# A change to a kernel

A Trainium2 kernel in raw Bass. Each change is traced through the code before it is run; then its result is given, and at the end why.

## The inputs

The reference program's inputs, by name, type and shape:

~~~text
x: float32 [32, 128, 128]
ctx_1024: float32 [32, 77, 128]
mask_1x1xSxS2_ik0: int32 [1, 1, 128, 77]
L0_xattn_W_q: float32 [128, 128]
L0_xattn_b_q: float32 [128]
L0_xattn_W_k: float32 [128, 128]
L0_xattn_b_k: float32 [128]
L0_xattn_W_v: float32 [128, 128]
L0_xattn_b_v: float32 [128]
L0_xattn_W_o: float32 [128, 128]
L0_xattn_b_o: float32 [128]
L0_ffn_Wp: float32 [128, 128]
L0_ffn_sim_matrix: float32 [8, 128]
L0_ffn_temperature: float32 []
L0_ffn_W1: float32 [8, 128, 512]
L0_ffn_b1: float32 [8, 512]
L0_ffn_W2: float32 [8, 512, 128]
L0_ffn_b2: float32 [8, 128]
~~~

## The kernel

This version passes the check below. Parts that the changes do not touch are left out, as marked.

~~~python
import concourse.bass as bass
from concourse import mybir
from contextlib import ExitStack
import math
def xattn_moe_kernel(nc, x, ctx, mask, w_q, b_q, w_k, b_k, w_v, b_v, w_o, b_o,
                     w_p, sim, temp, w1, b1, w2, b2, out):
    f32, bf16, i32, u32 = mybir.dt.float32, mybir.dt.bfloat16, mybir.dt.int32, mybir.dt.uint32
    ALU, ACT, AX = mybir.AluOpType, mybir.ActivationFunctionType, mybir.AxisListType
    NB, S, D = x.shape
    SK = ctx.shape[1]
    NE, _, F = w1.shape
    H = 16
# ... lines 13 to 15 left out
    NTOK = NB * S
    NP = NB // 2
    TOPK = 2
# ... lines 19 to 28 left out
    PART = NB * 3 // 4
    N_TILES = (NTOK * TOPK + NE * (P - 1)) // P
    FULL_TILES = -(-(PART * S * TOPK - NE * (P - 1)) // P)
    PART_DONE = (PART * S * TOPK + NE * (P - 1)) // P
    PART_TILES = [FULL_TILES, N_TILES - FULL_TILES]
    ROW = 132
    SKIP = 1 << 20
    RING = 2
    FRING = 8
    N_CONSTS = 16
    N_ZEROS = 3
    AHEAD = 3
    DRAINED = 20
# ... lines 42 to 47 stand in the diff
    assert (NE - 1) * FC < 32
    lists = nc.dram_tensor("lists", (NE * REGION, ROW), f32, kind="Internal").ap()
    results = nc.dram_tensor("results", (TOPK * NTOK, D), f32, kind="Internal").ap()
    est = ExitStack()
    with est:
        def sb(name, shape, dt=f32):
            return est.enter_context(nc.sbuf_tensor(name, shape, dt))
        def sem(name):
            return est.enter_context(nc.semaphore(name))
        identf = sb("identf", [P, P])
        identb = sb("identb", [P, P], bf16)
# ... lines 59 to 66 left out
        dests = sb("dests", [P, NB, TOPK], i32)
# ... lines 68 to 122 left out
        x2 = sb("x2", [P, NB, D])
        rows = sb("rows", [P, RING, 2, TOPK, ROW])
# ... lines 125 to 130 left out
        diff = sb("diff", [P, NB])
        ohs = sb("ohs", [P, 2, TOPK, NE])
# ... lines 133 to 135 left out
        prod = sb("prod", [P, 2 * TOPK, NE])
        slots = sb("slots", [P, RING, 2 * TOPK], i32)
# ... lines 138 to 158 left out
        didx = sb("didx", [P, FRING], i32)
# ... lines 160 to 163 left out
        expd = sb("expd", [P, NB])
        den = sb("den", [P, NB])
        p1 = sb("p1", [P, NB])
        p2 = sb("p2", [P, NB])
        xt = sb("xt", [P, FRING, ROW])
        w1c = sb("w1c", [P, 2, F])
        xtT = sb("xtT", [P, 2, P])
        h = sb("h", [P, 2, F])
        hT = sb("hT", [P, 2, F])
        eo = sb("eo", [P, FRING, D])
        CH = 4
# ... lines 175 to 181 stand in the diff
        ps_t = est.enter_context(nc.psum_tensor("ps_t", [P, 2, 512], f32))
        ps_x = est.enter_context(nc.psum_tensor("ps_x", [P, 512], f32))
        ps_o = est.enter_context(nc.psum_tensor("ps_o", [P, 512], f32))
        tabs = [[bank[:, 512 - (n + 1) * PTT:512 - n * PTT] for n in range(3)] for bank in (ps_s[:, 0, :], ps_o)]
        assert HG * SK <= 512 - 3 * PTT
        l_w, l_sim, l_bqk, l_mask, l_rows, l_ffn = (
            sem(n) for n in ("l_w", "l_sim", "l_bqk", "l_mask", "l_rows", "l_ffn"))
        consts, filled, prefilled = sem("consts"), sem("filled"), sem("prefilled")
        wt_done, wt_copied, wpt_copied, simt_copied = (sem(n) for n in ("wt_done", "wt_copied", "wpt_copied", "simt_copied"))
        sim_sqd, sim_inv, sim_dir, simt_done, wgp_done, wgp_copied = (
            sem(n) for n in ("sim_sqd", "sim_inv", "sim_dir", "simt_done", "wgp_done", "wgp_copied"))
        mask_step, mask_ready, bvo_done, bo_ready = sem("mask_step"), sem("mask_ready"), sem("bvo_done"), sem("bo_ready")
        zeroed, itemp, headmask4_ready, bqs_ready = (sem(n) for n in ("zeroed", "itemp", "headmask4_ready", "bqs_ready"))
        x_loaded = [sem(f"x_loaded{r}") for r in range(RING)]
        c_loaded = [sem(f"c_loaded{r}") for r in range(RING)]
        scattered = [sem(f"scattered{r}") for r in range(RING)]
        names = ("bn1 ln1 bn2 ln2 var1 var2 n2_ready rs1 rs2 rn_ready xn_ready xb_ready xT_done xT_ready q_done q_ready cT_done cT_ready k_done k_ready "
                 "kbd_ready v_done v_ready s_done maxA max23 subA sub2 expA exp2 exp3 t0_done t1_done t2_done t3_done "
                 "t0_ready t1_ready t2_ready t3_ready sums_ready rec_ready recx_ready recT_done recT_ready av_done cx_ready "
                 "o_done x2_ready xn2_ready dest_ready xn2T_done xn2T_ready g_done sq_ready dots_ready "
                 "gv_ready top_ready idx_ready diff_ready ohs_ready sel_ready selmid_ready selsum_ready "
                 "rank_done rk_ready prod_ready slot_ready").split()
        E = {n: sem(n) for n in names}
# ... lines 205 to 222 stand in the diff
            assert known(b) or b.min_val >= 0
            if known(b):
                b = min(b, n - 1)
            if not known(b) or b >= 0:
                eng.wait_ge(s, b + 1)
        def after_b(eng, s, b):
            after(eng, s, b, NB)
        def after_tile(eng, s, j):
            after(eng, s, j, N_TILES)
        def settled(eng):
            eng.nop(nofuse=True)
        def after_dma(eng, ring, b, r, n=16):
            assert known(b) or b.min_val >= r
            if not known(b) or b >= 0:
                eng.wait_ge(ring[r], (b - r) * (n // len(ring)) + n)
        def steps(eng, step, first, last, lo, hi, body=RING, between=None):
            n = (hi - lo + 1) // body * body
            for i in range(first, lo + 1):
                if between is not None:
                    between(i)
                if i < lo:
                    step(i, i)
            with eng.Fori(lo, lo + n - body + 1, body) as i0:
                for u in range(body):
                    step(i0 + u, lo + u)
            for i in range(lo + n, last + 1):
                step(i, i)
        def has(i, k, n=NP):
            return not known(i) or 0 <= i + k < n
# ... lines 252 to 255 left out
        def _(sp):
            def step(J, m):
                r = m % RING
                if has(J, 0):
                    after(sp, E["xn_ready"], J - RING)
                    after(sp, E["xb_ready"], J - RING)
                    sp.dma_start(xin[:, r, :, :], (x[2 * J:2 * J + 2, :, :] if known(J) else x[bass.ds(J * 2, 2), :, :]
                                                   ).rearrange("a s d -> s a d")).then_inc(x_loaded[r], 16)
                    after(sp, E["cT_done"], J - RING)
                    sp.dma_start(cin[0:SK, r, :, :], (ctx[2 * J:2 * J + 2, :, :] if known(J) else ctx[bass.ds(J * 2, 2), :, :]
                                                      ).rearrange("a s d -> s a d")).then_inc(c_loaded[r], 16)
            step(0, 0)
            sp.dma_start(wnat[:, 1, :], w_k).then_inc(l_w, 16)
            sp.dma_start(wnat[:, 0, :], w_q).then_inc(l_w, 16)
            sp.dma_start(simn[:, :], sim).then_inc(l_sim, 16)
            sp.dma_start(b1n[:, :], b1.rearrange("e (c f) -> (e c) f", f=P)).then_inc(l_sim, 16)
            sp.dma_start(maski[:, :], mask.rearrange("a b q k -> (a b q) k")).then_inc(l_mask, 16)
            step(1, 1)
            sp.dma_start(w1s[:, :].rearrange("p (e f) -> p e f", e=NE), w1.rearrange("e d f -> d e f")).then_inc(l_ffn, 16)
            sp.dma_start(w2s[:, :].rearrange("p (e c d) -> p e c d", e=NE, c=FC),
                          w2.rearrange("e (c p) d -> p e c d", p=P)).then_inc(l_ffn, 16)
            sp.dma_start(b2s[:, :], b2.rearrange("e d -> (e d)").partition_broadcast(P)).then_inc(l_ffn, 16)
            steps(sp, step, RING, NP - 1, RING, NP - 1)
            sp.wait_ge(filled, 1)
            for e in range(NE):
                sp.dma_start(lists[e * REGION:e * REGION + P, :], fill[:, :]).then_inc(prefilled, 16)
            def rows_are_there(part, batches):
                for r in range(RING):
                    sp.wait_ge(scattered[r], batches // (2 * RING) * 16 * 2 * TOPK)
                sp.wait_ge(rows_ready, part + 1)
            sp.wait_ge(prefilled, 16 * NE)
# ... lines 287 to 294 stand in the diff
            early = PART_TILES[0] // FRING * FRING
            steps(sp, load_tile, 0, early - 1, FRING, early - 1, FRING)
            rows_are_there(1, NB)
            res = results.rearrange("(k c t p) d -> c k p t d", k=TOPK, t=CH, p=P)
            def all_returned(tiles):
                for r in range(FRING):
# ... lines 301 to 307 stand in the diff
            for j in range(late, max(N_TILES, late + PART // CH)):
                if j < N_TILES:
                    load_tile(j, j)
                if j < late + PART // CH:
                    load_results(j - late)
# ... lines 313 to 323 stand in the diff
            nc.gpsimd.memset(identf[:, :], 0.0).then_inc(consts, 1)
            nc.gpsimd.memset(onesb[:, :], 1.0).then_inc(consts, 1)
            nc.gpsimd.memset(headmask[:, :], 1.0).then_inc(consts, 1)
            nc.gpsimd.memset(neghalf[:, :], -0.5).then_inc(consts, 1)
            nc.gpsimd.memset(fill[:, :], 0.0).then_inc(consts, 1)
            nc.gpsimd.memset(selsum[:, 0, 0, :], 0.0).then_inc(consts, 1)
            pool.wait_ge(consts, 6)
            nc.gpsimd.affine_select(out=identf[:, :], in_=identf[:, :], compare_op=ALU.not_equal, fill=1.0, base=0,
                                    pattern=[[-1, P]], channel_multiplier=1).then_inc(consts, 1)
            nc.gpsimd.affine_select(out=headmask[:, :], in_=headmask[:, :], compare_op=ALU.is_ge, fill=0.0, base=0,
                                    pattern=[[-DH, H]], channel_multiplier=1).then_inc(consts, 1)
# ... lines 335 to 342 left out
            nc.gpsimd.iota(starts[:, 2, :, :], [[0, 2], [F, NE]], base=0, channel_multiplier=0,
                           allow_small_or_imprecise_dtypes=True).then_inc(consts, 1)
            nc.gpsimd.iota(list_base[:, :, :], [[0, 2], [REGION, NE]], base=P, channel_multiplier=0,
                           allow_small_or_imprecise_dtypes=True).then_inc(consts, 1)
            nc.gpsimd.iota(iota_p[:, :], [[1, 1]], base=0, channel_multiplier=1,
                           allow_small_or_imprecise_dtypes=True).then_inc(consts, 1)
            nc.gpsimd.iota(dests[:, :, :], [[P, NB], [NTOK, TOPK]], base=0, channel_multiplier=1).then_inc(consts, 1)
            nc.gpsimd.iota(fill[:, D:D + 1].bitcast(i32), [[1, 1]], base=SKIP, channel_multiplier=0).then_inc(filled, 1)
            pool.wait_ge(consts, N_CONSTS)
            pool.dma_start(bo_row[:, :], b_o.partition_broadcast(P)).then_inc(l_rows, 16)
# ... lines 353 to 365 stand in the diff
                r = m % RING
                after_dma(pool, scattered, J - RING, r, 16 * 2 * TOPK)
                settled(pool)
                nc.gpsimd.tensor_copy(rows[:, r, :, :, D:D + 1].rearrange("p s k o -> p (s k o)").bitcast(i32), pair(dests, J)
                                      ).then_inc(E["dest_ready"], 1)
            def similarity():
                pool.wait_ge(sim_sqd, 1)
                nc.gpsimd.tensor_scalar(sim_n2[:, 1:2], sim_n2[:, 0:1], NORM_EPS2, 1.0, ALU.max, ALU.mult).then_inc(sim_inv, 1)
                pool.wait_ge(sim_inv, 1)
                nc.gpsimd.tensor_tensor(sim_n2[:, 2:3], sim_n2[:, 1:2], neghalf[0:NE, :], ALU.pow).then_inc(sim_inv, 1)
                pool.wait_ge(sim_inv, 2)
                pool.wait_ge(itemp, 1)
                nc.gpsimd.tensor_tensor(sim_n2[:, 3:4], sim_n2[:, 2:3], invtemp[0:NE, :], ALU.mult).then_inc(sim_inv, 1)
            def first_power(J, m):
# ... lines 380 to 383 left out
                nc.gpsimd.tensor_scalar(ve1[:, :], mv1[:, r, :, 1], LN_EPS, 1.0, ALU.add, ALU.mult).then_inc(E["var1"], 1)
# ... lines 385 to 387 left out
            def second_power(J, m):
# ... lines 389 to 392 left out
                nc.gpsimd.tensor_scalar(ve2[:, :], mv2[:, r, :, 1], LN_EPS, 1.0, ALU.add, ALU.mult).then_inc(E["var2"], 1)
# ... lines 394 to 396 left out
            def gate_power(J, m):
# ... lines 398 to 401 left out
                nc.gpsimd.tensor_scalar(n2c[:, :], n2[:, r, :], NORM_EPS2, 1.0, ALU.max, ALU.mult).then_inc(E["n2_ready"], 1)
# ... lines 403 to 405 left out
            def first_norm(J, m):
# ... lines 407 to 410 left out
                for s in range(2):
                    last = nc.gpsimd.tensor_scalar(xn[:, s, :], xin[:, r, s, :], mv1[:, r, s, 0:1], rstd1[:, r, s:s + 1],
                                                   ALU.subtract, ALU.mult)
                last.then_inc(E["xn_ready"], 1)
            def residual_start(J, m):
                r = m % 2
                after_dma(pool, x_loaded, J, r)
                nc.gpsimd.tensor_tensor(pair(x2, J).rearrange("p (a n) -> p a n", a=2), xin[:, r, :, :],
                                        bo[:, :].unsqueeze(1).to_broadcast([P, 2, D]), ALU.add).then_inc(E["xb_ready"], 1)
            def keys_by_head(J, m):
                after(pool, E["k_ready"], J)
                after_b(pool, E["s_done"], J * 2 - 3)
                nc.gpsimd.tensor_tensor(kbd[:, m % 2, :, :, :], kT[:, :, :].unsqueeze(2).to_broadcast([P, 2, HG, SK]),
                                        headmask4[:, :].unsqueeze(1).unsqueeze(3).to_broadcast([P, 2, HG, SK]), ALU.mult
                                        ).then_inc(E["kbd_ready"], 1)
            def step(J, m):
# ... lines 427 to 439 left out
                if has(J, -2, NP - 2):
                    scatter(J - 2, m - 2, 1)
                if has(J, -1, NP - 1):
                    gate_power(J - 1, m - 1)
                if has(J, -2, NP - 2):
                    scatter(J - 2, m - 2, 0)
                if has(J, -1, NP - 2):
                    destinations(J - 1, m - 1)
                if has(J, 0):
                    second_power(J, m)
# ... lines 450 to 461 stand in the diff
                nc.gpsimd.indirect_dma_start(results, bass.IndirectOffsetOnAxis(ap=didx[:, r:r + 1], axis=0),
                                             eo[:, r, :], None, bounds_check=TOPK * NTOK - 1, oob_is_err=False
                                             ).then_inc(returned[r], 16)
# ... lines 465 to 484 stand in the diff
                for b in mine:
                    nc.gpsimd.tensor_tensor(x2[:, b, :], ys[:, c, 0, b % CH, :], x2[:, b, :], ALU.add).then_inc(pool_sum1, 1)
                for b in mine:
                    pool.wait_ge(pool_sum1, summed_before(b + 1, True))
                    nc.gpsimd.tensor_tensor(x2[:, b, :], ys[:, c, 1, b % CH, :], x2[:, b, :], ALU.add).then_inc(pool_sum2, 1)
        @block.tensor
        def _(pe):
            pe.wait_ge(l_w, 16 * 5)
            pe.wait_ge(consts, N_CONSTS)
            for n in range(4):
# ... lines 495 to 513 left out
            def scores(J, m, s):
# ... lines 515 to 518 left out
                for g in range(G):
                    rws = slice(g * QR, (g + 1) * QR)
# ... lines 521 to 578 left out
            def turn_context(J, m):
                r = m % 2
                after_dma(pe, c_loaded, J, r)
# ... lines 582 to 607 left out
            def step(J, m):
# ... lines 609 to 621 left out
                if known(J - 1) and J - 1 == PART // 2 + 3:
                    after_b(pe, E["subA"], 2 * (J - 1) - 1)
                    count_rows(PART // 2 - 1, ps_s[:, 0, 512 - NE:512])
# ... lines 625 to 651 left out
                if known(J - 2) and J - 2 == NP - 1:
                    after_b(pe, E["subA"], NB - 1)
# ... lines 654 to 746 left out
            steps(pe, step, 1, 17, 6, 14)
# ... lines 748 to 750 left out
            def tile(j, m):
                if has(j, 2, N_TILES):
                    r, q = m % 2, (m + 2) % FRING
                    after_dma(pe, xt_loaded, j + 2, q)
                    after_tile(pe, FE["xtT_ready"], j)
                    nc.tensor.transpose(ps_u[r][:, 0:P], xt[:, q, 0:D], identf[:, :]).then_inc(FE["xtT_done"], 1)
                if has(j, 1, N_TILES):
                    r = (m + 1) % 2
                    after_tile(pe, FE["xtT_ready"], j + 1)
                    after_tile(pe, FE["w1c_ready"], j + 1)
                    after_tile(pe, FE["h_ready"], j - 1)
# ... lines 762 to 764 left out
                    last.then_inc(FE["up_done"], 1)
                if has(j, -1, N_TILES):
# ... lines 767 to 770 left out
                    after_tile(pe, FE["act_ready"], j - 1)
                    after_tile(pe, FE["eo_ready"], b - 2)
# ... lines 773 to 775 left out
                    last.then_inc(FE["down_done"], 1)
            def between(j):
# ... lines 778 to 787 left out
                elif j == DRAINED - 1:
                    after(pe, E["rk_ready"], NP - 1)
                    count_rows(NP - 1, ps_x[:, 0:NE])
                elif j == DRAINED + 8:
                    after(pe, E["xn2T_ready"], NP - 1)
                    tables(1)
                elif j == DRAINED + 11:
                    pe.wait_ge(tab_ready, 5)
            steps(pe, tile, -2, N_TILES, DRAINED + 11, N_TILES - 3, FRING, between)
        @block.scalar
        def _(act):
# ... lines 799 to 804 left out
            nc.scalar.activation(warm[:, :], neghalf[:, :], ACT.Exp)
# ... lines 806 to 831 left out
            def exp_first(J, s):
                p = pr[:, s, 0:HA, :].rearrange("p h k -> p (h k)")
                after_b(act, E["subA"], J * 2 + s)
                nc.scalar.activation(p, p, ACT.Exp).then_inc(E["expA"], 1)
            def exp_second(J, s):
                p = pr[:, s, HA:HB, :].rearrange("p h k -> p (h k)")
                after_b(act, E["sub2"], J * 2 + s)
                nc.scalar.activation(p, p, ACT.Exp).then_inc(E["exp2"], 1)
            def exp_last(J, m, s):
# ... lines 841 to 846 left out
                for hd in range(HB, H):
                    last = nc.scalar.activation(pr[:, s, hd, :], ps_s[:, 3, (hd - HB) * SK:(hd - HB + 1) * SK], ACT.Exp,
# ... lines 849 to 928 left out
                if has(J, -2, NP - 1):
                    turned(J - 2)
                if has(J, -1):
                    probs_out(J - 1, 1, 2)
                if has(J, -1):
                    sums_out(J - 1)
            act.wait_ge(zeroed, N_ZEROS)
            act.wait_ge(bqs_ready, 1)
            step(-1, -1)
            act.wait_ge(wt_done, 2)
# ... lines 939 to 944 stand in the diff
                r = m % 2
                if has(j, 2, N_TILES):
                    b = j + 2
                    e = act.value_load(tab_w[0:1, b:b + 1] if known(b) else tab_w[0:1, bass.ds(b, 1)],
                                       min_val=0, max_val=(NE - 1) * F)
                    after_tile(act, FE["up_done"], j)
                    settled(act)
                    nc.scalar.activation(w1c[:, r, :], w1s[:, bass.ds(e, F)], ACT.Copy).then_inc(FE["w1c_ready"], 1)
                if has(j, 0, N_TILES):
                    after_tile(act, FE["h_ready"], j)
                    after_tile(act, FE["down_done"], j - 2)
                    nc.scalar.activation(hT[:, r, :], h[:, r, :], ACT.Gelu).then_inc(FE["act_ready"], 1)
            def between(j):
                if j == 4:
                    turned(NP - 1)
                elif j == 8:
                    gated(NP - 1, NP - 1)
                elif j == DRAINED + 11:
# ... lines 963 to 977 stand in the diff
            nc.vector.memset(ones16[:, :], 1.0).then_inc(zeroed, 1)
            nc.vector.memset(rows[:, :, :, :, :], 0.0).then_inc(zeroed, 1)
            dve.wait_ge(zeroed, N_ZEROS)
            dve.wait_ge(consts, N_CONSTS)
            nc.vector.tensor_reduce(headmask4[:, :], headmask[:, :].rearrange("p (g j) -> p j g", g=G), AX.X, ALU.add
                                    ).then_inc(headmask4_ready, 1)
            dve.wait_ge(l_bqk, 16 * 3)
            nc.vector.tensor_scalar(bqs[:, :], bq[:, :], SCALE, None, ALU.mult).then_inc(bqs_ready, 1)
            def bank(n, nb=1):
                return ps_s[:, n:n + nb, 0:HG * SK].rearrange("p n (h k) -> p n h k", k=SK)
# ... lines 988 to 994 left out
            def less_maximum(J, s, n):
# ... lines 996 to 1000 left out
                hd = slice(n * HG, (n + nb) * HG)
                nc.vector.tensor_tensor(pr[:, s, hd, :].rearrange("p (n h) k -> p n h k", h=HG), bank(n, nb),
                                        grouped(mx[:, s, hd]).unsqueeze(3).to_broadcast([P, nb, HG, SK]),
                                        ALU.add).then_inc(E["subA" if n == 0 else "sub2"], 1)
            def sum_most(J, m, s):
                after_b(dve, E["exp2"], J * 2 + s)
                nc.vector.tensor_reduce(sums[:, m % 2, s, 0:HB], pr[:, s, 0:HB, :], AX.X, ALU.add).then_inc(E["sums_ready"], 1)
            def reciprocals(J, m):
                after_b(dve, E["sums_ready"], J * 2 + 1)
                after_b(dve, E["exp3"], J * 2 + 1)
                nc.vector.reciprocal(rec[:, :], sums[:, m % 2, :, :].rearrange("p s h -> p (s h)")).then_inc(E["rec_ready"], 1)
# ... lines 1012 to 1016 left out
            def context(J):
# ... lines 1018 to 1020 left out
                nc.vector.tensor_tensor(cxT[:, :], ps_o[:, 0:256], recT[:, :], ALU.mult).then_inc(E["cx_ready"], 1)
            def residual(J):
                after(dve, E["o_done"], J)
                after(dve, E["xb_ready"], J)
                nc.vector.tensor_tensor(pair(x2, J), ps_o[:, 256:512], pair(x2, J), ALU.add).then_inc(E["x2_ready"], 1)
            def at(ap, b):
                return ap[:, b, :] if known(b) else ap[:, bass.ds(b, 1), :].rearrange("p a n -> p (a n)")
            def second_stats(J):
# ... lines 1029 to 1031 left out
                for s in range(2):
                    last = nc.vector.bn_stats(st2[:, s, :], at(x2, J * 2 + s))
# ... lines 1034 to 1041 left out
            def first_stats(J, m):
                after_dma(dve, x_loaded, J, m % RING)
# ... lines 1044 to 1055 left out
            def second_norm(J, m):
# ... lines 1057 to 1059 left out
                after_dma(dve, scattered, J - RING, m % RING, 16 * 2 * TOPK)
                for s in range(2):
                    last = nc.vector.tensor_scalar(rows[:, m % RING, s, :, 0:D], at(x2, J * 2 + s).unsqueeze(1).to_broadcast([P, TOPK, D]),
                                                   mv2[:, r, s, 0:1], rstd2[:, r, s:s + 1], ALU.subtract, ALU.mult)
                last.then_inc(E["xn2_ready"], 1)
            def gates(J, m):
# ... lines 1066 to 1068 left out
                for s in range(2):
                    last = nc.vector.tensor_scalar(gv[:, s, :], dots[:, s, :], rn[:, r, s:s + 1], MASKED, ALU.mult, ALU.max)
# ... lines 1071 to 1077 left out
            def best_places(J):
# ... lines 1079 to 1083 left out
                dcol = diff[:, 2 * J:2 * J + 2] if known(J) else diff[:, bass.ds(J * 2, 2)]
                nc.vector.tensor_tensor(dcol, top8[:, :, 1], top8[:, :, 0], ALU.subtract).then_inc(E["diff_ready"], 1)
            def one_hots(J):
                after(dve, E["idx_ready"], J)
                nc.vector.tensor_tensor(ohs[:, :, :, :], iota_e[:, 0:NE].unsqueeze(1).unsqueeze(1).to_broadcast([P, 2, TOPK, NE]),
                                        idx8[:, :, 0:TOPK].unsqueeze(3).to_broadcast([P, 2, TOPK, NE]), ALU.is_equal
                                        ).then_inc(E["ohs_ready"], 1)
            def chosen(J):
                after(dve, E["ohs_ready"], J)
                after(dve, E["rank_done"], J - 1)
                nc.vector.tensor_tensor(sel[:, :, :], ohs[:, :, 0, :], ohs[:, :, 1, :], ALU.add).then_inc(E["sel_ready"], 1)
            def chosen_sum(J, m):
# ... lines 1096 to 1098 left out
                nc.vector.tensor_tensor(selsum[:, r, 1, :], selsum[:, r, 0, :], sel[:, 0, :], ALU.add).then_inc(E["selmid_ready"], 1)
            def chosen_sums(J, m):
                r = m % 2
                after(dve, E["selmid_ready"], J)
                nc.vector.tensor_tensor(selsum[:, 1 - r, 0, :], selsum[:, r, 1, :], sel[:, 1, :], ALU.add).then_inc(E["selsum_ready"], 1)
            def ranks(J):
                after(dve, E["rank_done"], J)
                nc.vector.tensor_tensor(rk[:, :, :], ps_x[:, 0:2 * NE].rearrange("p (s e) -> p s e", s=2), list_base[:, :, :], ALU.add
                                        ).then_inc(E["rk_ready"], 1)
            def rows_of_lists(J):
                after(dve, E["rk_ready"], J)
                nc.vector.tensor_tensor(prod[:, :, :].rearrange("p (s k) e -> p s k e", s=2), ohs[:, :, :, :],
                                        rk[:, :, :].unsqueeze(2).to_broadcast([P, 2, TOPK, NE]), ALU.mult).then_inc(E["prod_ready"], 1)
            def rows_taken(J, m):
                after(dve, E["prod_ready"], J)
                with nc.allow_low_precision(reason="rows are whole numbers below 2**24, summed in float32"):
                    nc.vector.tensor_reduce(slots[:, m % RING, :], prod[:, :, :], AX.X, ALU.add).then_inc(E["slot_ready"], 1)
# ... lines 1116 to 1120 left out
            def tables(part, stage):
                if stage == 0:
# ... lines 1123 to 1132 left out
                if part == 0 and stage == 0:
                    written(nc.vector.tensor_copy(tiles_i[:, 0, 0, :], cnt0[:, :]),
                            nc.vector.tensor_scalar(tiles_i[:, 0, 1, :], cnt0[:, :], float(P - 1), None, ALU.add),
                            nc.vector.scalar_tensor_tensor(starts[:, 1, 0, :], cnt0[:, :], -float(P), list_base[:, 0, :],
                                                           ALU.add, ALU.add))
                elif part == 0 and stage == 1:
                    written(nc.vector.tensor_scalar(tiles_i[:, 1, :, :], tiles_i[:, 0, :, :], P.bit_length() - 1, None,
                                                    ALU.arith_shift_right))
                elif part == 0 and stage == 2:
                    written(nc.vector.tensor_copy(tiles0[:, :, :], tiles_i[:, 1, :, :]))
                elif part == 0 and stage == 3:
                    written(nc.vector.tensor_tensor_scan(cum[:, 0:W], ones16[:, 0:W], now, 0.0, ALU.mult, ALU.add))
                elif part == 1 and stage == 0:
                    written(nc.vector.tensor_copy(cnt[:, :], ps_x[:, 0:NE]))
                elif part == 1 and stage == 1:
                    written(nc.vector.tensor_scalar(tiles_i[:, 0, 0, :], cnt[:, :], float(P - 1), None, ALU.add),
                            nc.vector.scalar_tensor_tensor(starts[:, 1, :, :], cnt[:, :].unsqueeze(1).to_broadcast([P, 2, NE]),
                                                           -float(P), list_base[:, :, :], ALU.add, ALU.add))
                elif part == 1 and stage == 2:
                    written(nc.vector.tensor_scalar(tiles_i[:, 1, 0, :], tiles_i[:, 0, 0, :], P.bit_length() - 1, None,
                                                    ALU.arith_shift_right))
                elif part == 1 and stage == 3:
                    written(nc.vector.tensor_copy(tiles1[:, :], tiles_i[:, 1, 0, :]))
                elif part == 1 and stage == 4:
# ... lines 1157 to 1159 left out
                elif part == 1 and stage == 5:
                    written(nc.vector.tensor_tensor_scan(cum[:, :], ones16[:, :], todo[:, :], 0.0, ALU.mult, ALU.add),
                            nc.vector.tensor_tensor(upto[:, :], done[:, :], todo[:, :], ALU.add))
                elif stage == HEADS[part]:
                    written(nc.vector.tensor_tensor(ahead[:, 0:W], now, cum[:, 0:W], ALU.subtract),
                            nc.vector.tensor_scalar(cmp[:, 0:W], cum[:, 0:W], iota_p[:, 0:1], None, ALU.is_le))
                elif stage == HEADS[part] + 1:
                    written(nc.vector.scalar_tensor_tensor(twice(starts[:, 0, :, :]), ahead[:, 0:W], float(P),
                                                           twice(list_base[:, :, :]), ALU.mult, ALU.add),
                            nc.vector.tensor_reduce(which[:, :], cmp[:, 0:W], AX.X, ALU.add))
                    if part == 0:
                        written(nc.vector.tensor_scalar(upto[:, 0:NE], ahead[:, 0:NE], float(FULL_TILES), 0.0, ALU.add, ALU.max))
                elif stage == HEADS[part] + 2:
# ... lines 1173 to 1175 left out
                elif stage == HEADS[part] + 3:
                    written(nc.vector.tensor_tensor(start_oh[:, :, 0:W], starts[:, :, :, :].rearrange("p n a e -> p n (a e)")[:, :, 0:W],
                                                    oh_t[:, 0:W].unsqueeze(1).to_broadcast([P, 3, W]), ALU.mult))
                elif stage == HEADS[part] + 4:
                    written(nc.vector.tensor_reduce(start[:, :], start_oh[:, :, 0:W], AX.X, ALU.add))
                elif stage == HEADS[part] + 5:
                    written(nc.vector.scalar_tensor_tensor(first[:, :], iota_p[:, :], float(P), start[:, 0:1], ALU.mult, ALU.add))
                elif stage == HEADS[part] + 6:
                    nc.vector.tensor_copy(cols[:, 0:1], start[:, 2:3]).then_inc(cols_ready, 1)
                    nc.vector.tensor_tensor(cols[:, 1:2], first[:, :], start[:, 1:2], ALU.min).then_inc(cols_ready, 1)
                elif stage == HEADS[part] + 7:
# ... lines 1187 to 1189 left out
            def table_rows(part):
# ... lines 1191 to 1193 left out
                nc.vector.tensor_scalar(bias_at[:, a:z], tabs[part][0][0:1, 0:z - a], float(FC) / F, None, ALU.mult
# ... lines 1195 to 1197 left out
                nc.vector.tensor_scalar(skip[:, a:z], tabs[part][2][:, 0:z - a], iota_p[:, 0:1], float(SKIP), ALU.is_gt, ALU.mult
# ... lines 1199 to 1203 left out
                nc.vector.scalar_tensor_tensor(tab_b[:, a:z], bias_at[:, a - AHEAD:z - AHEAD], 32.0, bias_at[:, a:z],
                                               ALU.mult, ALU.add).then_inc(tab_ready, 1)
# ... lines 1206 to 1208 left out
            def step(J, m):
# ... lines 1210 to 1241 left out
                if known(J - 0) and J - 0 == PART // 2 + 3:
# ... lines 1243 to 1245 left out
                if known(J) and J == PART // 2 + 3 + 0:
# ... lines 1247 to 1249 left out
                if known(J) and J == PART // 2 + 3 + 0:
# ... lines 1251 to 1253 left out
                if known(J) and J == PART // 2 + 3 + 0:
# ... lines 1255 to 1257 left out
                if known(J) and J == PART // 2 + 3 + 0:
# ... lines 1259 to 1261 left out
                if known(J) and J == PART // 2 + 3 + 0:
# ... lines 1263 to 1265 left out
                if known(J) and J == PART // 2 + 3 + 0:
# ... lines 1267 to 1269 left out
                if known(J) and J == PART // 2 + 3 + 0:
# ... lines 1271 to 1273 left out
                if known(J) and J == PART // 2 + 3 + 0:
# ... lines 1275 to 1277 left out
                if known(J) and J == PART // 2 + 3 + 0:
# ... lines 1279 to 1283 left out
                if known(J) and J == PART // 2 + 3 + 0:
# ... lines 1285 to 1287 left out
                if known(J) and J == PART // 2 + 3 + 0:
# ... lines 1289 to 1291 left out
                if known(J) and J == PART // 2 + 3 + 0:
# ... lines 1293 to 1297 left out
            nc.vector.tensor_scalar(negb[:, :, :], maski[:, :].unsqueeze(1).to_broadcast([P, HG, SK]), 0.0, MASKED,
                                    ALU.is_equal, ALU.mult).then_inc(mask_ready, 1)
# ... lines 1300 to 1303 left out
            nc.vector.reciprocal(anyk[:, 1:2], anyk[:, 0:1]).then_inc(mask_step, 1)
            dve.wait_ge(mask_step, 3)
            nc.vector.tensor_scalar(anyk[:, 2:3], anyk[:, 1:2], 0.0, None, ALU.mult).then_inc(mask_step, 1)
            step(-1, -1)
            dve.wait_ge(mask_step, 4)
            dve.wait_ge(l_rows, 16 * 2)
            nc.vector.reciprocal(invtemp[:, :], tempc[:, :]).then_inc(itemp, 1)
            dve.wait_ge(bvo_done, 1)
            nc.vector.scalar_tensor_tensor(bo[:, :], bo_row[:, :], anyk[:, 2:3], ps_t[:, 0, 0:D], ALU.add, ALU.add).then_inc(bo_ready, 1)
            steps(dve, step, 0, 17, 6, 13)
            dve.wait_ge(tab_ready, 3)
# ... lines 1315 to 1320 stand in the diff
                    both = dve.value_load(tab_b[0:1, t:t + 1] if known(t) else tab_b[0:1, bass.ds(t, 1)],
                                          min_val=0, max_val=33 * (NE - 1) * FC)
                    e1, e2 = both % 32, both // 32 * (D // FC)
                if has(j, -1, N_TILES):
                    q = (m - 1) % FRING
                    after_dma(dve, returned, j - 1 - FRING, q)
                    after_tile(dve, FE["down_done"], j - 1)
                    nc.vector.tensor_tensor(eo[:, q, :], ps_s[:, 2 + (m - 1) % 2, 0:D], b2s[:, bass.ds(e2, D)], ALU.add
                                            ).then_inc(FE["eo_ready"], 1)
                if has(j, 3, N_TILES):
                    r = (m + 1) % 2
# ... lines 1332 to 1337 stand in the diff
                    after_tile(dve, FE["up_done"], j + 2)
                    nc.vector.tensor_tensor(h[:, r, :].rearrange("p (c t) -> p c t", c=FC),
                                            ps_s[:, r, :].rearrange("p (c t) -> p c t", c=FC),
                                            b1T[:, bass.ds(e1, FC)].unsqueeze(2).to_broadcast([P, FC, P]), ALU.add
                                            ).then_inc(FE["h_ready"], 1)
            def between(j):
                if j == 0:
                    second_norm(NP - 1, NP - 1)
                    gates(NP - 2, NP - 2)
                    best(NP - 2)
                elif j == 1:
                    best_places(NP - 2)
                    one_hots(NP - 2)
                elif j == 2:
# ... lines 1352 to 1357 stand in the diff
                    rows_of_lists(NP - 2)
                    rows_taken(NP - 2, NP - 2)
                elif j == 12:
                    gates(NP - 1, NP - 1)
                    best(NP - 1)
                elif j == 13:
                    best_places(NP - 1)
                    one_hots(NP - 1)
                elif j == 14:
                    chosen(NP - 1)
                    chosen_sum(NP - 1, NP - 1)
                    chosen_sums(NP - 1, NP - 1)
                elif j == 17:
                    ranks(NP - 1)
                elif j == 18:
                    rows_of_lists(NP - 1)
                    rows_taken(NP - 1, NP - 1)
                elif DRAINED <= j < DRAINED + 7:
                    for stage in range((j - DRAINED) * 2, (j - DRAINED) * 2 + 2):
                        tables(1, stage)
                elif j == DRAINED + 8:
                    table_rows(1)
# ... lines 1380 to 1403 stand in the diff
_OUTS = [((32, 128, 128), 'float32')]
def kernel(**inputs):
    import numpy as _np
    import concourse.bacc as _bacc
    from concourse import mybir as _mybir
    from concourse.bass_utils import run_bass_kernel_spmd as _run
    nc = _bacc.Bacc("TRN2", target_bir_lowering=False, num_devices=1)
    arrays, args = {}, []
    for name in _INS:
        a = _np.ascontiguousarray(inputs[name])
# ... lines 1414 to 1422 left out
~~~

## The check

Each version is built for the chip and then run in the instruction-level simulator with its race detector on. The run must end, and the outputs must be finite and agree with the reference within bounds. A version can fail by a data race, a semaphore race, a deadlock, NaN or inf, wrong values, a read of memory that it has not written, or a refusal by the build. The simulator fills memory that was never written with NaN and refuses most reads of bytes that still belong to an earlier tile.

## Change 1, to the kernel above

~~~diff
--- before.py
+++ after.py
@@ -42,6 +42,8 @@
     HEADS = (4, 6)
     TAB_STAGES = [n + 8 for n in HEADS]
     PTT = 64
+    EARLY = 8
+    POOL_OF_8 = (2, 5, 7)
     assert NB % 4 == 0 and PART % 4 == 0 and max(PART_TILES) + AHEAD <= PTT
     assert HG * SK <= 512 and HG == 4
     TT = N_TILES + AHEAD
@@ -175,7 +177,7 @@
         ys = sb("ys", [P, NB // CH, TOPK, CH, D])
         warm = sb("warm", [P, 1])
         def on_pool(b):
-            return b % 8 in (2, 5, 7)
+            return b >= EARLY and b % 8 in POOL_OF_8
         def summed_before(b, pool):
             return sum(on_pool(n) == pool for n in range(b))
         ps_s = est.enter_context(nc.psum_tensor("ps_s", [P, 4, 512], f32))
@@ -205,18 +207,21 @@
         cnt_done, cnt_copied, tab_step, cols_ready, rows_ready, again_ready, again_T, skip_ready, tab_ready, p_step, bias_step = (
             sem(n) for n in ("cnt_done", "cnt_copied", "tab_step", "cols_ready", "rows_ready", "again_ready", "again_T", "skip_ready",
                              "tab_ready", "p_step", "bias_step"))
+        exp_ready, all_given = sem("exp_ready"), sem("all_given")
         xt_loaded = [sem(f"xt_loaded{r}") for r in range(FRING)]
         returned = [sem(f"returned{r}") for r in range(FRING)]
         fnames = "xtT_done xtT_ready didx_ready w1c_ready up_done h_ready act_ready down_done eo_ready".split()
         FE = {n: sem(n) for n in fnames}
-        y_loaded = [sem("y_loaded_part0")] + [sem(f"y_loaded{c}") for c in range(PART // CH, NB // CH)]
+        y_loaded = [sem(f"y_loaded{c}") for c in range(NB // CH)]
         sum1, sum2, weighted, pool_sum1, pool_sum2, stored = (
             sem(n) for n in ("sum1", "sum2", "weighted", "pool_sum1", "pool_sum2", "stored"))
         def after_y(eng, c):
-            if c < PART // CH:
-                eng.wait_ge(y_loaded[0], 16 * TOPK * (PART // CH))
-            else:
-                eng.wait_ge(y_loaded[c - PART // CH + 1], 16 * TOPK)
+            eng.wait_ge(y_loaded[c], 16 * TOPK)
+        def store(eng, c):
+            eng.wait_ge(sum2, summed_before(CH * (c + 1), False))
+            eng.wait_ge(pool_sum2, summed_before(CH * (c + 1), True))
+            eng.dma_start(out[c * CH:(c + 1) * CH, :, :].rearrange("t p d -> p t d"), x2[:, c * CH:(c + 1) * CH, :]
+                          ).then_inc(stored, 16)
         def known(b):
             return isinstance(b, int)
         def after(eng, s, b, n=NP):
@@ -287,8 +292,8 @@
             rows_are_there(0, PART)
             def load_tile(j, m):
                 r = m % FRING
-                after(sp, FE["xtT_done"], j - FRING)
-                after_dma(sp, returned, j - FRING, r)
+                after_tile(sp, FE["xtT_done"], j - FRING)
+                after_tile(sp, FE["didx_ready"], j - FRING)
                 row = sp.value_load(tab_r[0:1, j:j + 1] if known(j) else tab_r[0:1, bass.ds(j, 1)],
                                     min_val=0, max_val=NE * REGION - P)
                 sp.dma_start(xt[:, r, :], lists[bass.ds(row, P), :]).then_inc(xt_loaded[r], 16)
@@ -301,7 +306,7 @@
                     sp.wait_ge(returned[r], len(range(r, tiles, FRING)) * 16)
             def load_results(c):
                 for k in range(TOPK):
-                    sp.dma_start(ys[:, c, k, :, :], res[c, k]).then_inc(y_loaded[max(0, c - PART // CH + 1)], 16)
+                    sp.dma_start(ys[:, c, k, :, :], res[c, k]).then_inc(y_loaded[c], 16)
             late = PART_DONE + FRING + 1
             steps(sp, load_tile, early, late - 1, early, late - 1, FRING)
             all_returned(PART_DONE)
@@ -313,11 +318,8 @@
             all_returned(N_TILES)
             for c in range(PART // CH, NB // CH):
                 load_results(c)
-            for c in range(NB // CH):
-                sp.wait_ge(sum2, summed_before(CH * (c + 1), False))
-                sp.wait_ge(pool_sum2, summed_before(CH * (c + 1), True))
-                sp.dma_start(out[c * CH:(c + 1) * CH, :, :].rearrange("t p d -> p t d"), x2[:, c * CH:(c + 1) * CH, :]
-                             ).then_inc(stored, 16)
+            for c in range(PART // CH, NB // CH):
+                store(sp, c)
             sp.wait_ge(stored, 16 * (NB // CH))
         @block.gpsimd
         def _(pool):
@@ -353,13 +355,13 @@
             pool.dma_start(tempc[:, :], temp.partition_broadcast(P)).then_inc(l_rows, 16)
             pool.wait_ge(zeroed, N_ZEROS)
             pool.wait_ge(headmask4_ready, 1)
-            def scatter(J, m, s):
+            def scatter(J, m, s, ks=range(TOPK)):
                 r = m % RING
                 after(pool, E["dest_ready"], J)
                 after(pool, E["xn2_ready"], J)
                 after(pool, E["slot_ready"], J)
                 settled(pool)
-                for k in range(TOPK):
+                for k in ks:
                     nc.gpsimd.indirect_dma_start(lists, bass.IndirectOffsetOnAxis(ap=slots[:, r, s * TOPK + k:s * TOPK + k + 1], axis=0),
                                                  rows[:, r, s, k, :], None).then_inc(scattered[r], 16)
             def destinations(J, m):
@@ -450,12 +452,16 @@
             step(-2, -2)
             step(-1, -1)
             steps(pool, step, 0, 15, 4, 13)
-            def give_back(j, m):
+            def places(j, m):
                 r = m % FRING
                 after_dma(pool, xt_loaded, j, r)
                 after_dma(pool, returned, j - FRING, r)
                 nc.gpsimd.tensor_tensor(didx[:, r:r + 1], xt[:, r, D:D + 1].bitcast(i32), skip[:, j:j + 1] if known(j) else
                                         skip[:, bass.ds(j, 1)], ALU.add).then_inc(FE["didx_ready"], 1)
+            def give_back(j, m):
+                r = m % FRING
+                if has(j, 1, N_TILES):
+                    places(j + 1, m + 1)
                 after_tile(pool, FE["didx_ready"], j)
                 after_tile(pool, FE["eo_ready"], j)
                 settled(pool)
@@ -465,20 +471,18 @@
             def between(j):
                 if j == 9:
                     gate_power(NP - 1, NP - 1)
-                elif j == 10:
-                    scatter(NP - 2, NP - 2, 0)
-                elif j == 13:
-                    scatter(NP - 2, NP - 2, 1)
-                elif j == 21:
-                    scatter(NP - 1, NP - 1, 0)
-                elif j == 24:
-                    scatter(NP - 1, NP - 1, 1)
+                elif 10 <= j < 14:
+                    scatter(NP - 2, NP - 2, (j - 10) // TOPK, [(j - 10) % TOPK])
+                elif 21 <= j < 25:
+                    scatter(NP - 1, NP - 1, (j - 21) // TOPK, [(j - 21) % TOPK])
                 elif j == DRAINED + 11:
                     pool.wait_ge(skip_ready, 2)
             destinations(NP - 2, NP - 2)
             destinations(NP - 1, NP - 1)
             pool.wait_ge(skip_ready, 1)
+            places(0, 0)
             steps(pool, give_back, 0, N_TILES - 1, DRAINED + 11, N_TILES - 1, FRING, between)
+            nc.gpsimd.memset(warm[:, :], 0.0).then_inc(all_given, 1)
             for c in range(NB // CH):
                 mine = [b for b in range(c * CH, (c + 1) * CH) if on_pool(b)]
                 pool.wait_ge(weighted, TOPK * summed_before(CH * (c + 1), True))
@@ -939,6 +943,8 @@
             nc.scalar.activation(wg[:, 0:D], ps_t[:, 1, 0:P], ACT.Copy).then_inc(wpt_copied, 1)
             nc.scalar.activation(b1T[:, 0:NE * FC], ps_t[:, 1, P:P + NE * FC], ACT.Copy).then_inc(wpt_copied, 1)
             steps(act, step, 0, 17, 5, 14)
+            act.wait_ge(E["diff_ready"], PART // 2)
+            nc.scalar.activation(expd[:, 0:PART], diff[:, 0:PART], ACT.Exp).then_inc(exp_ready, 1)
             act.wait_ge(l_ffn, 16 * 3)
             act.wait_ge(tab_ready, 3)
             def tile(j, m):
@@ -963,15 +969,22 @@
                     act.wait_ge(tab_ready, 5)
             steps(act, tile, -2, N_TILES - 1, DRAINED + 11, N_TILES - 3, FRING, between)
             act.wait_ge(E["diff_ready"], NP)
-            nc.scalar.activation(expd[:, :], diff[:, :], ACT.Exp).then_inc(p_step, 1)
-            act.wait_ge(p_step, 5)
-            for c in range(NB // CH):
+            nc.scalar.activation(expd[:, PART:NB], diff[:, PART:NB], ACT.Exp).then_inc(exp_ready, 1)
+            def weigh(c):
                 after_y(act, c)
                 for b in range(c * CH, (c + 1) * CH):
                     if on_pool(b):
                         for k, p in enumerate((p1, p2)):
                             y = ys[:, c, k, b % CH, :]
                             nc.scalar.activation(y, y, ACT.Copy, scale=p[:, b:b + 1]).then_inc(weighted, 1)
+            act.wait_ge(p_step, 3)
+            for c in range(PART // CH):
+                weigh(c)
+            for c in range(PART // CH):
+                store(act, c)
+            act.wait_ge(p_step, 6)
+            for c in range(PART // CH, NB // CH):
+                weigh(c)
         @block.vector
         def _(dve):
             nc.vector.memset(vpad[:, :, :, :], 0.0).then_inc(zeroed, 1)
@@ -1315,6 +1328,24 @@
             dve.wait_ge(wpt_copied, 2)
             dve.wait_ge(l_ffn, 16 * 3)
             ps_u = [ps_t[:, 0, :], ps_t[:, 1, :]]
+            def chances(part, stage):
+                s = slice(0, PART) if part == 0 else slice(PART, NB)
+                if stage == 0:
+                    dve.wait_ge(exp_ready, part + 1)
+                    nc.vector.tensor_scalar(den[:, s], expd[:, s], 1.0, None, ALU.add).then_inc(p_step, 1)
+                elif stage == 1:
+                    dve.wait_ge(p_step, 3 * part + 1)
+                    nc.vector.reciprocal(p1[:, s], den[:, s]).then_inc(p_step, 1)
+                else:
+                    dve.wait_ge(p_step, 3 * part + 2)
+                    nc.vector.tensor_tensor(p2[:, s], expd[:, s], p1[:, s], ALU.mult).then_inc(p_step, 1)
+            def first_sum(b):
+                nc.vector.scalar_tensor_tensor(x2[:, b, :], ys[:, b // CH, 0, b % CH, :], p1[:, b:b + 1], x2[:, b, :],
+                                               ALU.mult, ALU.add).then_inc(sum1, 1)
+            def second_sum(b):
+                dve.wait_ge(sum1, summed_before(b + 1, False))
+                nc.vector.scalar_tensor_tensor(x2[:, b, :], ys[:, b // CH, 1, b % CH, :], p2[:, b:b + 1], x2[:, b, :],
+                                               ALU.mult, ALU.add).then_inc(sum2, 1)
             def tile(j, m):
                 t = j - 1 + AHEAD
                 if has(j, -1, N_TILES) or has(t, 0, N_TILES):
@@ -1332,6 +1363,15 @@
                     after_tile(dve, FE["up_done"], j + 1)
                     after_tile(dve, FE["xtT_done"], j + 3)
                     nc.vector.tensor_copy(xtT[:, r, :], ps_u[r][:, 0:P]).then_inc(FE["xtT_ready"], 1)
+                if known(j) and j >= N_TILES - EARLY:
+                    b = j - (N_TILES - EARLY)
+                    if b == 0:
+                        dve.wait_ge(p_step, 3)
+                    if b % CH == 0:
+                        after_y(dve, b // CH)
+                    first_sum(b)
+                    if b > 0:
+                        second_sum(b - 1)
                 if has(j, 2, N_TILES):
                     r = m % 2
                     after_tile(dve, FE["act_ready"], j)
@@ -1352,6 +1392,8 @@
                     chosen(NP - 2)
                     chosen_sum(NP - 2, NP - 2)
                     chosen_sums(NP - 2, NP - 2)
+                elif 7 <= j < 10:
+                    chances(0, j - 7)
                 elif j == 5:
                     ranks(NP - 2)
                 elif j == 6:
@@ -1380,24 +1422,17 @@
                 elif j == DRAINED + 11:
                     dve.wait_ge(tab_ready, 5)
             steps(dve, tile, -3, N_TILES, DRAINED + 11, N_TILES - 4, FRING, between)
-            nc.vector.memset(den[:, :], 1.0).then_inc(p_step, 1)
-            dve.wait_ge(p_step, 2)
-            nc.vector.tensor_tensor(den[:, :], den[:, :], expd[:, :], ALU.add).then_inc(p_step, 1)
-            dve.wait_ge(p_step, 3)
-            nc.vector.reciprocal(p1[:, :], den[:, :]).then_inc(p_step, 1)
-            dve.wait_ge(p_step, 4)
-            nc.vector.tensor_tensor(p2[:, :], expd[:, :], p1[:, :], ALU.mult).then_inc(p_step, 1)
-            dve.wait_ge(p_step, 5)
-            for c in range(NB // CH):
+            for stage in range(3):
+                chances(1, stage)
+            dve.wait_ge(all_given, 1)
+            second_sum(EARLY - 1)
+            for c in range(EARLY // CH, NB // CH):
                 mine = [b for b in range(c * CH, (c + 1) * CH) if not on_pool(b)]
                 after_y(dve, c)
                 for b in mine:
-                    nc.vector.scalar_tensor_tensor(x2[:, b, :], ys[:, c, 0, b % CH, :], p1[:, b:b + 1], x2[:, b, :],
-                                                   ALU.mult, ALU.add).then_inc(sum1, 1)
+                    first_sum(b)
                 for b in mine:
-                    dve.wait_ge(sum1, summed_before(b + 1, False))
-                    nc.vector.scalar_tensor_tensor(x2[:, b, :], ys[:, c, 1, b % CH, :], p2[:, b:b + 1], x2[:, b, :],
-                                                   ALU.mult, ALU.add).then_inc(sum2, 1)
+                    second_sum(b)
 _INS = ['x', 'ctx_1024', 'mask_1x1xSxS2_ik0', 'L0_xattn_W_q', 'L0_xattn_b_q', 'L0_xattn_W_k', 'L0_xattn_b_k',
         'L0_xattn_W_v', 'L0_xattn_b_v', 'L0_xattn_W_o', 'L0_xattn_b_o', 'L0_ffn_Wp', 'L0_ffn_sim_matrix',
         'L0_ffn_temperature', 'L0_ffn_W1', 'L0_ffn_b1', 'L0_ffn_W2', 'L0_ffn_b2']
~~~

### Trace

1. The hunks in order:
 - `EARLY = 8` and `POOL_OF_8`; `on_pool(b)` is now false for b < 8, which changes `summed_before`.
 - New semaphores `exp_ready`, `all_given`; `y_loaded` becomes one semaphore per chunk; a shared `store(eng, c)`.
 - `load_tile` waits on `xtT_done` through `after_tile`, and on `didx_ready` in place of `returned`.
 - SP stores only chunks from `PART // CH`; ACT stores the others.
 - `scatter` takes `ks`; Pool spreads its scatters over j = 10..13 and 21..24.
 - `places(j)` is split from `give_back` and runs one tile ahead; a memset of `warm` increments `all_given`.
 - ACT computes `expd` in two halves and calls `weigh` and `store`.
 - DVE gains `chances`, `first_sum`, `second_sum`; sums run inside `tile` for late j; the tail is rewritten.

2. Constants. `h` is viewed as "(c t)" with t = P over 512 columns, so FC = 4. `(NE - 1) * FC < 32` allows NE up to 8, and `ones16` scanned at full width with two halves points to 8. With NB = 32, S = 128: N_TILES = (8192 + 1016)//128 = 71, PART = 24, FULL_TILES = 41, PART_DONE = 55, `late` = 64, DRAINED + 11 = 31.

3. xt slot reuse. May tile j land in xt slot r while tile j-8 is still read? PE reads `xt[:, q, 0:D]` and increments `xtT_done`; Pool reads column D and increments `didx_ready`. `load_tile` waits for both at j-8. For j = 40 that is `xtT_done` ≥ 33 and `didx_ready` ≥ 33. The two readers are covered.

4. didx slot reuse. `places(j)` waits `after_dma(pool, returned, j - FRING, r)` before writing `didx[:, r:r+1]`. In `give_back(20)`, `places(21)` waits for the return of tile 13, issued seven trips earlier. No self-wait arises.

5. Does reading skip one tile earlier get ahead of `skip_ready` ≥ 2? The wait sits in `between(31)`, and `places(31)` now runs in `give_back(30)`, before it. Part 0 has `PART_TILES[0]` = 41 tiles, so column 31 belongs to the part already covered by `skip_ready` ≥ 1. The exact bounds a, z are left out; with 41 there is ample distance.

6. Scatters: slots of NP-2 come from DVE's `between(6)`, those of NP-1 from `between(18)`, both before Pool's 10 and 21. DVE at 18 needs returns only up to tile 9. No cycle. `warm` was written by ACT at the start, and Pool's memset follows waits on `eo_ready`, which descend from ACT's `act_ready`.

7. Part-0 chances: ACT waits `diff_ready` ≥ 12, which covers columns 0..23, then increments `exp_ready`. DVE at j = 7, 8, 9 raises `p_step` to 1, 2, 3; part 1 waits 4 and 5 and ends at 6. ACT's waits for 3 and 6 agree.

8. Could the `after_y` inside DVE's tile 63 hang? SP issues `load_results(0)` after `all_returned(55)`, which needs `eo_ready` through tile 54. DVE reaches tile 63 with eo written through 62. Loads of tiles up to 63 come before `all_returned`. So it can proceed.

9. In-loop sums by hand. `steps(dve, tile, -3, N_TILES, 31, N_TILES - 4, FRING, between)`: hi = 67, n = 37//8*8 = 32, so the Fori covers 31..62 and the known tail is `range(63, 72)`, that is j = 63..71. The condition is `known(j) and j >= N_TILES - EARLY`, with b = j - 63.
 - j = 63: b = 0, wait `p_step` 3, `after_y(0)`, `first_sum(0)`.
 - j = 67: b = 4, `after_y(1)`, `first_sum(4)`, `second_sum(3)`.
 - j = 70: b = 7, `first_sum(7)`, `second_sum(6)`.
 - j = 71: b = 8, `after_y(2)`, `first_sum(8)`, `second_sum(7)`.
 Is the ninth trip excluded anywhere? `last + 1` in `steps` includes j = N_TILES, needed for the eo of tile 70, and the condition has no upper bound. The ninth trip happens, whatever NE is.

10. What follows repeats it. After the loop, `second_sum(EARLY - 1)` is `second_sum(7)` again, and the loop from c = 2 has mine = [8, 9, 11], so `first_sum(8)` runs again. x2 for batch 7 gains its second expert output twice, and batch 8 its first one twice.

11. Semaphore counts. After tile 71 `sum1` = 9 and `sum2` = 8. ACT's `store(1)` waits `sum2` ≥ `summed_before(8, False)` = 8 and `pool_sum2` ≥ 0. That is met by the first `second_sum(7)`. The DMA then reads `x2[:, 4:8, :]` while the second `second_sum(7)`, held only by `all_given` and `sum1` ≥ 8, reads and writes `x2[:, 7, :]`. Nothing orders these two.

12. The shift carries on. `second_sum(8)` waits `sum1` ≥ 9, already true before the repeated `first_sum(8)` completes; the following `second_sum(9)` waits 10, reached by that repeat instead of `first_sum(9)`. The Trainium skill (VectorE: DVE Perf Modes) states that the pipeline drain does not make a same-engine read-after-write safe, so this wait no longer protects x2. `store(2)` waits `sum2` ≥ 11: count 9 after the repeat, 11 after batches 8 and 9, so x2 of batch 11 can be read before its write. The first repeat itself is ordered: `chances(1, ...)` waits on later DVE increments of `p_step`.

13. Forecast. The ninth trip is certain on every schedule. It gives wrong sums for batches 7 and 8, but these would only show when outputs are compared. Before that, the surplus increments leave the store of chunk 1 against the repeated `second_sum(7)`, and first sums against second sums, unordered, which a race detector would meet during the run. A data race is expected first, wrong values next.

Verdict before the run: it fails with a data race (chance of passing: 3 in 100).

### Result

The version deadlocked.

~~~text
DeadlockException: Deadlock detected!
simulate(): machine quiescent with 5 timeline(s) still parked — deadlock:
  The program has branches, so an instruction said to be still to come may never run.
  Core 0: PL is stuck at I-1716 (EventSemaphore, just before kernel.py:459): xt_loaded7 (Sem220) is 128 and must be >= 144. Everything found on this core that adds to it has run; SP I-620 (DMACopy, kernel.py:299) is the last in program order.
  Core 0: DVE is stuck at I-10373 (EventSemaphore, just before kernel.py:1347): all_given (Sem212) is 0 and must be >= 1. PL I-1732 (Memset, kernel.py:485) would add 1, but comes 8 instructions after I-1716, where PL is stuck.
  Core 0: SP is stuck at I-762 (EventSemaphore, just before kernel.py:309): returned6 (Sem227) is 128 and must be >= 144. PL I-1729 (DMACopy, kernel.py:468) adds 16 on each pass of its loop, and PL is stuck in that loop at I-1716.
  Core 0: ACT is stuck at I-7605 (EventSemaphore, just before kernel.py:223): sum2 (Sem247) is 8 and must be >= 11. DVE I-10374 (TensorScalarPtr, kernel.py:1347) would add 1, but comes 1 instruction after I-10373, where DVE is stuck; 15 more instructions would add to it.
  Core 0: PE is stuck at I-10434 (EventSemaphore, just after kernel.py:778): barrier_Pool_Activation_PE_DVE_SP_release (Sem97) is 0 and must be >= 1. PL I-10441 (EventSemaphore) would add 4, but comes 31 instructions after I-1716, where PL is stuck.
~~~

## Trying a fix

Pool waits for `xt_loaded7` at 144, but SP's loads have ended at 128. In `after_dma`, (71 - 7) * 2 + 16 = 144: this is `places(71)`, while the tiles are 0 to 70. The change lets `give_back` look one tile ahead under `has(j, 1, N_TILES)`, which is always true for a register j, yet leaves hi at `N_TILES - 1`. So n = 40 and the Fori runs 31 to 70. Tile 70's return, SP's `returned6` at 144, and `all_given` stand behind that wait. The hi must be `N_TILES - 2`, as other engines subtract their look-ahead; then 63 to 70 are known. ACT's `sum2` of 8 confirms the ninth trip of steps 9 and 10, another missing upper bound, so j needs one there too.

~~~diff
--- before.py
+++ after.py
@@ -482,5 +482,5 @@
             pool.wait_ge(skip_ready, 1)
             places(0, 0)
-            steps(pool, give_back, 0, N_TILES - 1, DRAINED + 11, N_TILES - 1, FRING, between)
+            steps(pool, give_back, 0, N_TILES - 1, DRAINED + 11, N_TILES - 2, FRING, between)
             nc.gpsimd.memset(warm[:, :], 0.0).then_inc(all_given, 1)
             for c in range(NB // CH):
@@ -1364,5 +1364,5 @@
                     after_tile(dve, FE["xtT_done"], j + 3)
                     nc.vector.tensor_copy(xtT[:, r, :], ps_u[r][:, 0:P]).then_inc(FE["xtT_ready"], 1)
-                if known(j) and j >= N_TILES - EARLY:
+                if known(j) and N_TILES - EARLY <= j < N_TILES:
                     b = j - (N_TILES - EARLY)
                     if b == 0:
~~~

With n = 32 the Fori ends at 62, the unrolled tail skips `places(71)`, and `give_back(70)` can reach its return and `all_given`. DVE's in-loop sums now end at b = 7, with `second_sum(7)` and `first_sum(8)` done once, so `sum1` and `sum2` match `summed_before`. The remaining risk is code that the deadlock hid: the `warm` memset, Pool's sums and the stores split between ACT and SP. Their counts agree, so a pass is likely. Chance of passing: 87 in 100.

The patched version passed the check.

The run confirms that the two patched lines together pass; neither was tested alone, and the patched version was not run on a chip. The patch cures the fault and gives up nothing of the change. "The hi must be `N_TILES - 2`" is too strict: with a body of 8 and lo = 31, every hi from 62 to 69 gives n = 32. The deadlock did not hide every store: the wait for `sum2` at 11 is that of `store(2)`, so ACT had passed the waits of `store(0)` and `store(1)`. The printed code shows no further place to mend.

## Why change 1 failed

The deciding rule comes from the code: `has` returns `not known(i) or 0 <= i + k < n`, so a look-ahead guard holds for known indices alone. Before the change `give_back` looked at no later tile, so register trips up to 70 were all in range. A chip would hang too (not run): no instruction can supply the missing increment, and the Trainium skill's page on hangs lists unsatisfiable waits as a cause.

The trace in hindsight. Step 4 stopped short. What it says of the `returned` wait holds, but it ran only `give_back(20)`, and did not follow the `xt_loaded` wait of `places`; step 5 tested only `places(31)`, in trip 30. The last trip was never run, and the new guard was in effect assumed to stop at N_TILES. Step 9 did the same `steps` arithmetic for DVE; applied to Pool's hi it would have shown trip 70 inside the `Fori`.

The ninth DVE trip of steps 9 and 10 is real: `second_sum(0)` to `second_sum(7)` had run, where eight trips would end at `second_sum(6)`. The patched version bounds it above.

Step 13 misjudged what is met first, and steps 10 to 12 take for granted that the sums after DVE's loop are reached. The repeated `second_sum(7)` and `first_sum(8)` lie behind `dve.wait_ge(all_given, 1)`, which was never met in the failing run, so neither those races nor the double sums occurred in it. They would remain likely if only Pool's loop were mended (not run).

To carry over. When a change makes a loop body look ahead under `has`, compute which trips the `Fori` covers on that engine: the highest register trip plus the look-ahead must stay below the tile count, because the guard does nothing there.
